# Tidying of the semaphore name table from which the block's five engine programs draw their semaphores

A Trainium2 kernel in raw Bass, reviewed for correctness before it was run.

## The reference

~~~python
import numpy as np
import jax
import jax.numpy as jnp
def _softmax(x, axis=-1):
    return jax.nn.softmax(x, axis=axis)
def _gelu(x):
    return jax.nn.gelu(x, approximate=True)
def _silu(x):
    return jax.nn.silu(x)
def _sigmoid(x):
    return jax.nn.sigmoid(x)
def _layernorm(x, axis=-1, eps=1e-05):
    m = jnp.mean(x, axis=axis, keepdims=True)
    v = jnp.var(x, axis=axis, keepdims=True)
    return (x - m) / jnp.sqrt(v + eps)
def _scatter_add(tgt, idx, src, axis=0):
    return tgt.at[idx].add(src)
def _segment_sum(src, seg, n):
    return jax.ops.segment_sum(src, seg, n)
kernel_name = 'mk_perceiver_d1_seqx_r2_d69334'
def setup_inputs(seed: int=0):
    np.random.seed(seed)
    _w = jnp.asarray
    def _rec_inputs():
        import jax
        import jax.numpy as jnp
        _rk = jax.random.key(seed)
        x = -0.0002928 + 1 * jax.random.normal(jax.random.fold_in(_rk, 1), (32, 32, 512), jnp.float32)
        _lenS = 32 - jax.random.randint(jax.random.fold_in(_rk, 7), (32,), 0, max(1, 32 // 4) + 1, jnp.int32)
        _lenS2 = 257 - jax.random.randint(jax.random.fold_in(_rk, 8), (32,), 0, max(1, 257 // 4) + 1, jnp.int32)
        _ctx_1024P = jax.random.normal(jax.random.fold_in(_rk, 11), (32, 16, 512), jnp.float32)
        _ctx_1024c = jax.random.dirichlet(jax.random.fold_in(_rk, 511), 0.3 * jnp.ones((16,), jnp.float32), (32, 257))
        _ctx_1024t = jnp.einsum('bsk,bkd->bsd', _ctx_1024c, _ctx_1024P)
        _ctx_1024t = _ctx_1024t * jax.lax.rsqrt(jnp.mean(jnp.square(_ctx_1024t)) + 1e-12) * 0.953939
        ctx_1024 = -1.39393e-06 + 0.999914 * (_ctx_1024t + 0.3 * jax.random.normal(jax.random.fold_in(_rk, 611), (32, 257, 512), jnp.float32))
        _validS = jnp.arange(32)[None, :] < _lenS[:, None]
        _validS2 = jnp.arange(257)[None, :] < _lenS2[:, None]
        _causal = jnp.tril(jnp.ones((32, 32), dtype=bool))
        mask_1x1xSxS2_ik0 = jnp.where(jnp.broadcast_to(_validS2[0:1, None, None, :], (1, 1, 32, 257)), 0, 1).astype(jnp.int32)
        return (x, ctx_1024, mask_1x1xSxS2_ik0)
    x, ctx_1024, mask_1x1xSxS2_ik0 = _rec_inputs()
    def _L0_xattn_setup():
        import jax, jax.numpy as jnp
        import numpy as np
        B, S, D, H = (2, 1024, 512, 16)
        DK = D // H
        key = jax.random.key(seed)
        ks = jax.random.split(key, 12)
        std = 1.0 / np.sqrt(D)
        inp = {'query': jax.random.normal(ks[0], (B, S, D), jnp.float32), 'key': jax.random.normal(ks[1], (B, S, D), jnp.float32), 'value': jax.random.normal(ks[2], (B, S, D), jnp.float32), 'mask': jnp.tril(jnp.ones((S, S), jnp.int32))[None, None, :, :], 'Wq': jax.random.normal(ks[3], (D, D), jnp.float32) * std, 'bq': jax.random.normal(ks[4], (D,), jnp.float32) * std, 'Wk': jax.random.normal(ks[5], (D, D), jnp.float32) * std, 'bk': jax.random.normal(ks[6], (D,), jnp.float32) * std, 'Wv': jax.random.normal(ks[7], (D, D), jnp.float32) * std, 'bv': jax.random.normal(ks[8], (D,), jnp.float32) * std, 'Wo': jax.random.normal(ks[9], (D, D), jnp.float32) * std, 'bo': jax.random.normal(ks[10], (D,), jnp.float32) * std}
        return inp
    _L0_xattn_all = _L0_xattn_setup()
    _L0_xattn_in = {k: v for k, v in _L0_xattn_all.items() if k in ('Wq', 'bq', 'Wk', 'bk', 'Wv', 'bv', 'Wo', 'bo')}
    del _L0_xattn_all
    def _L0_attn_setup():
        import jax, jax.numpy as jnp
        import numpy as np
        D = 512
        def _bind(a, b):
            return jnp.fft.irfft(jnp.fft.rfft(a, axis=-1) * jnp.fft.rfft(b, axis=-1), n=a.shape[-1], axis=-1)
        def _unbind(s, q):
            return jnp.fft.irfft(jnp.fft.rfft(s, axis=-1) * jnp.conj(jnp.fft.rfft(q, axis=-1)), n=q.shape[-1], axis=-1)
        key = jax.random.key(seed)
        ks = jax.random.split(key, 7)
        scale = 1.0 / np.sqrt(D)
        x = jax.random.normal(ks[0], (4, 2048, D), dtype=jnp.float32)
        Wq = jax.random.normal(ks[1], (D, D), dtype=jnp.float32) * scale
        Wk = jax.random.normal(ks[2], (D, D), dtype=jnp.float32) * scale
        Wv = jax.random.normal(ks[3], (D, D), dtype=jnp.float32) * scale
        bq = jnp.zeros((D,), jnp.float32)
        bk = jnp.zeros((D,), jnp.float32)
        bv = jnp.zeros((D,), jnp.float32)
        return {'x': x, 'Wq': Wq, 'bq': bq, 'Wk': Wk, 'bk': bk, 'Wv': Wv, 'bv': bv}
    _L0_attn_all = _L0_attn_setup()
    _L0_attn_in = {k: v for k, v in _L0_attn_all.items() if k in ('Wq', 'bq', 'Wk', 'bk', 'Wv', 'bv')}
    del _L0_attn_all
    def _L0_ffn_setup():
        import jax, jax.numpy as jnp
        import numpy as np
        D = 512
        H = 2048
        E = 8
        B, N = (2, 1024)
        key = jax.random.key(seed)
        ks = jax.random.split(key, 5)
        x = jax.random.normal(ks[0], (B, N, D), dtype=jnp.float32)
        W1 = jax.random.normal(ks[1], (E, D, H), dtype=jnp.float32) / np.sqrt(D)
        W2 = jax.random.normal(ks[2], (E, H, D), dtype=jnp.float32) / np.sqrt(H)
        Wg = jax.random.normal(ks[3], (D, E), dtype=jnp.float32) / np.sqrt(D)
        bg = jax.random.normal(ks[4], (E,), dtype=jnp.float32) * 0.01
        return {'x': x, 'W1': W1, 'W2': W2, 'Wg': Wg, 'bg': bg}
    _L0_ffn_all = _L0_ffn_setup()
    _L0_ffn_in = {k: v for k, v in _L0_ffn_all.items() if k in ('W1', 'W2', 'Wg', 'bg')}
    del _L0_ffn_all
    return {'x': x, 'ctx_1024': ctx_1024, 'mask_1x1xSxS2_ik0': mask_1x1xSxS2_ik0, 'L0_xattn_Wq': _L0_xattn_in['Wq'], 'L0_xattn_bq': _L0_xattn_in['bq'], 'L0_xattn_Wk': _L0_xattn_in['Wk'], 'L0_xattn_bk': _L0_xattn_in['bk'], 'L0_xattn_Wv': _L0_xattn_in['Wv'], 'L0_xattn_bv': _L0_xattn_in['bv'], 'L0_xattn_Wo': _L0_xattn_in['Wo'], 'L0_xattn_bo': _L0_xattn_in['bo'], 'L0_attn_Wq': _L0_attn_in['Wq'], 'L0_attn_bq': _L0_attn_in['bq'], 'L0_attn_Wk': _L0_attn_in['Wk'], 'L0_attn_bk': _L0_attn_in['bk'], 'L0_attn_Wv': _L0_attn_in['Wv'], 'L0_attn_bv': _L0_attn_in['bv'], 'L0_ffn_W1': _L0_ffn_in['W1'], 'L0_ffn_W2': _L0_ffn_in['W2'], 'L0_ffn_Wg': _L0_ffn_in['Wg'], 'L0_ffn_bg': _L0_ffn_in['bg']}
def reference(x, ctx_1024, mask_1x1xSxS2_ik0, L0_xattn_Wq, L0_xattn_bq, L0_xattn_Wk, L0_xattn_bk, L0_xattn_Wv, L0_xattn_bv, L0_xattn_Wo, L0_xattn_bo, L0_attn_Wq, L0_attn_bq, L0_attn_Wk, L0_attn_bk, L0_attn_Wv, L0_attn_bv, L0_ffn_W1, L0_ffn_W2, L0_ffn_Wg, L0_ffn_bg):
    import jax
    import jax.numpy as jnp
    def _L0_xattn_ref(query, key, value, mask, Wq, bq, Wk, bk, Wv, bv, Wo, bo):
        import jax, jax.numpy as jnp
        import numpy as np
        B, S, D, H = (2, 1024, 512, 16)
        DK = D // H
        b = query.shape[0]
        Q = query @ Wq.T + bq
        K = key @ Wk.T + bk
        V = value @ Wv.T + bv
        Q = Q.reshape(b, -1, H, DK).transpose(0, 2, 1, 3)
        K = K.reshape(b, -1, H, DK).transpose(0, 2, 1, 3)
        V = V.reshape(b, -1, H, DK).transpose(0, 2, 1, 3)
        scores = jnp.einsum('bhqd,bhkd->bhqk', Q, K) / jnp.sqrt(jnp.float32(DK))
        scores = jnp.where(mask == 0, -jnp.inf, scores)
        weights = jax.nn.softmax(scores, axis=-1)
        attn = jnp.einsum('bhqk,bhkd->bhqd', weights, V)
        attn = attn.transpose(0, 2, 1, 3).reshape(b, -1, D)
        return attn @ Wo.T + bo
    def _L0_attn_ref(x, Wq, bq, Wk, bk, Wv, bv):
        import jax, jax.numpy as jnp
        import numpy as np
        D = 512
        def _bind(a, b):
            return jnp.fft.irfft(jnp.fft.rfft(a, axis=-1) * jnp.fft.rfft(b, axis=-1), n=a.shape[-1], axis=-1)
        def _unbind(s, q):
            return jnp.fft.irfft(jnp.fft.rfft(s, axis=-1) * jnp.conj(jnp.fft.rfft(q, axis=-1)), n=q.shape[-1], axis=-1)
        q = jnp.einsum('bsd,de->bse', x, Wq) + bq
        k = jnp.einsum('bsd,de->bse', x, Wk) + bk
        v = jnp.einsum('bsd,de->bse', x, Wv) + bv
        x_k = _bind(k, v)
        s = jnp.sum(x_k, axis=1, keepdims=True)
        out = _unbind(s, q)
        return out
    def _L0_ffn_ref(x, W1, W2, Wg, bg):
        import jax, jax.numpy as jnp
        import numpy as np
        D = 512
        H = 2048
        E = 8
        B, N = (2, 1024)
        b, n, d = x.shape
        e = Wg.shape[1]
        xf = x.reshape(b * n, d)
        logits = xf @ Wg + bg
        one_hot = jax.nn.one_hot(jnp.argmax(logits, axis=-1), e, dtype=x.dtype)
        h = jax.nn.gelu(jnp.einsum('td,edh->eth', xf, W1), approximate=True)
        y = jnp.einsum('eth,ehd->etd', h, W2)
        out = jnp.einsum('etd,te->td', y, one_hot)
        return out.reshape(b, n, d)
    x = x + _L0_xattn_ref(_layernorm(x, axis=-1), ctx_1024, ctx_1024, mask_1x1xSxS2_ik0, L0_xattn_Wq, L0_xattn_bq, L0_xattn_Wk, L0_xattn_bk, L0_xattn_Wv, L0_xattn_bv, L0_xattn_Wo, L0_xattn_bo)
    x = x + _L0_attn_ref(_layernorm(x, axis=-1), L0_attn_Wq, L0_attn_bq, L0_attn_Wk, L0_attn_bk, L0_attn_Wv, L0_attn_bv)
    x = x + _L0_ffn_ref(_layernorm(x, axis=-1), L0_ffn_W1, L0_ffn_W2, L0_ffn_Wg, L0_ffn_bg)
    return x
_drawn_inputs = setup_inputs
def setup_inputs(seed=0):
    import zlib
    import numpy as np
    out = dict(_drawn_inputs(seed))
    spreads = {'L0_attn_bq': (0.0, 0.1), 'L0_attn_bk': (0.0, 0.1), 'L0_attn_bv': (0.0, 0.1)}
    factors = {'L0_xattn_bk': 64.0,
     'L0_ffn_W1': 57.772,
     'L0_ffn_W2': 48.014,
     'L0_ffn_Wg': 51.044,
     'L0_ffn_bg': 64.0}
    for name, (base, spread) in spreads.items():
        noise = np.random.default_rng([zlib.crc32(name.encode()), seed]).standard_normal(out[name].shape)
        drawn = base * np.exp(spread * noise) if base else spread * noise
        out[name] = jnp.asarray(drawn.astype(out[name].dtype))
    for name, factor in factors.items():
        out[name] = (out[name] * factor).astype(out[name].dtype)
    return out
~~~

## The kernel before

This version passed the check below.

Parts that the change does not touch are left out, as marked.

~~~python
from contextlib import ExitStack
from itertools import count
import concourse.bass as bass
from concourse import mybir
F32 = mybir.dt.float32
F16 = mybir.dt.float16
I32 = mybir.dt.int32
U32 = mybir.dt.uint32
ALU = mybir.AluOpType
ACT = mybir.ActivationFunctionType
AX_X = mybir.AxisListType.X
P = 128
B, S, D = 32, 32, 512
L = 257
H = 16
DK = D // H
KC = D // P
HC = P // DK
T = B * S
NT = T // P
PB = 2
STEPS = B // PB
LM = 256
PAIRS = PB * KC
E, FF = 8, 2048
FC = FF // P
CAP = 160
CB = CAP - P
ROUNDS = -(-T // CAP)
PIECES = 8
NF = D // 2
HT = NT // 2
EPS = 1e-5
SX = 2.0 ** 8
SW = 2.0 ** 12
SK = 2.0 ** 6
SP_ = 2.0 ** 12
SF = 2.0 ** 8
SG = 2.0 ** 6
S2 = 2.0 ** 7
SH = 2.0 ** 3
NEG = -1e30
ISD = 1.0 / (float(DK) ** 0.5)
def perceiver_block(nc, i, out):
    ctx = ExitStack()
    with ctx:
        def sem(name):
            return ctx.enter_context(nc.semaphore(name))
        KB = 1024
        arena = ctx.enter_context(nc.sbuf_tensor("arena", [P, 204 * KB // 4], F32))
        banks = [ctx.enter_context(nc.psum_tensor(f"bank{n}", [P, 512], F32)) for n in range(8)]
        BA, BB, BC, BD, BE, BF, BG, BH = banks
        proj_banks = (BA, BB)
        TR_BANKS = (BE, BF, BG, BH)
        FOLD_BANKS = (BC, BA, BD, BB)
# ... lines 56 to 162 left out
        W_HALF = 4 * KB
        wt_off = 204 * KB - 7 * W_HALF
        assert wt_off >= xa.at
        spare_at = [wt_off, wt_off + 2 * W_HALF, wt_off + 4 * W_HALF]
        a_at = [wt_off + (1 + 2 * n) * W_HALF for n in range(3)]
        wt_stage = [view(a, [KC, D], F32) for a in a_at]
        wt_a = [view(a, [2, D], F32) for a in a_at]
        wt_b = [view(a + W_HALF, [2, D], F32) for a in a_at]
        wt_sum = [view(a, [2, D], F32) for a in spare_at]
        wt = [[[view(base + n * W_HALF // 2, [2, D], F16) for n in range(2)] for base in (a_at[k], spare_at[k])]
              for k in range(3)]
        xhat0 = view(wt_off, [NT, D], F32)
        wq_stage, wk_stage = ctx_stage
        wv_stage, wo_stage = wt_stage[2], view(p_off, [KC, D], F32)
        xhat1 = view(q_off, [NT, D], F32)
        ln1T = [[view(wk_off + (half * 2 + n) * 4 * KB, [KC, D], F16) for n in range(2)] for half in range(2)]
        fa = Region(stage_off, 204 * KB)
        dft_off = fa.at
        dft = [fa.take([2, 2, NF], F16) for _ in range(2)]
        idft = fa.take([KC, NF], F32)
        wf_off = fa.at
        wf = [[fa.take([KC, D], F16) for _ in range(2)] for _ in range(3)]
        assert fa.at <= kT_off
        spec_off = fa.at
        spec = [[fa.take([KC, D], F32) for _ in range(2)] for _ in range(3)]
        after_spec = fa.at
        prod = view(dft_off, [2, D], F32)
        PW = KC * 512
        PIECE = 8 * KB
        e_stage = [view((172 + 8 * n) * KB, [PW], F32) for n in range(4)]
        assert wo_off + 3 * PIECE <= dft_off and after_spec + PIECE <= 172 * KB
        piece_at = [wo_off, wo_off + PIECE, wo_off + 2 * PIECE, after_spec,
                    wf_off, wf_off + PIECE, wf_off + 2 * PIECE, dft_off]
        w_hl = [[view(at + n * PIECE // 2, [PW], F16) for n in range(2)] for at in piece_at]
        l2_f = xhat1
        l2_hl = [[view(wk_off + (half * 2 + n) * 4 * KB, [HT, D], F16) for n in range(2)] for half in range(2)]
        def l2_tile(n, t):
            return l2_hl[t // HT][n][:, t % HT]
        ea = Region(spec_off, after_spec)
        l2T = ea.take([NT, 2, KC, P], F16)
        hid_hl = [ea.take([FC, CAP], F16) for _ in range(2)]
        hid_f = [ea.take([2, CAP], F32) for _ in range(4)]
        xs = ea.take([KC, 2, CAP], F16)
        yT = ea.take([KC, CAP], F32)
        y_rows = [ea.take([D], F32), ea.take([D], F32, parts=CB)]
        x2_rows = [ea.take([D], F32), ea.take([D], F32, parts=CB)]
        names = """x_landed0 x_landed1 x_landed2 ident_landed consts_landed wq_landed wk_landed wv_landed wo_landed ctxl_landed bias_landed
        ctx_landed0 ctx_landed1 dft_landed idft_landed wt_landed0 wt_landed1 wt_landed2 ab_landed out_landed
        vlast_stored vl_landed
        ln_var ln_rstd ln_out tr_ps tr_hi tr_free w_hi w_lo bq_done q_ps q_f32 q_hi q_lo ctxl_split last_ps last_hi last_lo
        bias_ps bias_done x_biased proj_ps proj_hi proj_free split_hi split_lo s_ps s_free s_max s_neg exp_done
        sums_sc recip_done p_hi p_lo q_ready vl_ready pt_ps pt_dve pt_act pv_ps pv_hi pv_free att_copied
        wo_ps x1_done fold_ps fold_hi fold_free wt_sums ab_split abias_ps abias_done wt_hi wt_lo spec_ps spec_done
        products unbound irfft_ps x2_done chain_dve chain_pool pool_waits
        gate_landed l2_shift l2_normal x2_stored wg_split l2_hi l2_lo lt_ps lt_done logits_ps onehot_done rank_ps count_ps routed
        e_landed0 e_landed1 e_landed2 e_landed3 e_hi e_lo perm_done xs_ps xs_done h_ps gelu_done h_hi h_lo
        y_ps y_done yt_ps y_out ids_done rows_landed scattered shifted ranks_moved""".split()
        s = {n: sem(n) for n in names}
        def from_zero(count):
            return max(count, 0) if isinstance(count, int) else count
        def lnT_tile(n, t):
            return lnT[n][:, :, t * P:(t + 1) * P]
        def ln1T_tile(n, t):
            return ln1T[t // HT][n][:, :, t % HT * P:(t % HT + 1) * P]
        def hl_passes(a, b):
            return ((a[0], b[0]), (a[0], b[1]), (a[1], b[0]))
        block = ctx.enter_context(nc.Block())
        @block.sync
        def _(sp):
            sp.dma_start(x_tok[:, 0:2], i["x_t"][:, 0:2]).then_inc(s["x_landed0"], 16)
            sp.dma_start(x_tok[:, 2:HT], i["x_t"][:, 2:HT]).then_inc(s["x_landed1"], 16)
            sp.dma_start(ident, i["ident"]).then_inc(s["ident_landed"], 16)
            sp.dma_start(wq_stage, i["wq_t"]).then_inc(s["wq_landed"], 16)
            sp.dma_start(x_tok[:, HT:NT], i["x_t"][:, HT:NT]).then_inc(s["x_landed2"], 16)
            for src, dst in ((i["ident16"], ident16), (i["bq"], bq_col), (i["bk"], bk_col),
                             (i["bv"], bv_col), (i["diag"], diag[0:2 * PAIRS]),
                             (i["own_head"], own_head)):
                sp.dma_start(dst, src).then_inc(s["consts_landed"], 16)
            for g in range(HC):
                sp.dma_start(mask_int[g * S:(g + 1) * S], i["mask"]).then_inc(s["consts_landed"], 16)
            sp.dma_start(wk_stage, i["wk_t"]).then_inc(s["wk_landed"], 16)
            sp.dma_start(ctxl_stage, i["ctx_last"]).then_inc(s["ctxl_landed"], 16)
            sp.dma_start(wv_stage, i["wv_t"]).then_inc(s["wv_landed"], 16)
            sp.dma_start(ab_stage, i["ab"]).then_inc(s["ab_landed"], 16)
            sp.dma_start(bo_bc, i["bo"].partition_broadcast(P)).then_inc(s["bias_landed"], 16)
            sp.dma_start(wo_stage, i["wo_t"]).then_inc(s["wo_landed"], 16)
            sp.wait_ge(s["w_lo"], 1)
            sp.dma_start(ctx_stage[0], i["ctx_t"][0]).then_inc(s["ctx_landed0"], 16)
            sp.wait_ge(s["w_lo"], 2)
            sp.dma_start(ctx_stage[1], i["ctx_t"][1]).then_inc(s["ctx_landed1"], 16)
            sp.wait_ge(s["tr_ps"], NT)
            sp.wait_ge(s["w_lo"], 3)
            for n in range(3):
                sp.dma_start(wt_stage[n], i["awt"][n].rearrange("p k c d -> p (k c) d")).then_inc(s[f"wt_landed{n}"], 16)
            for src, dst in ((i["slot_iota"], slot_iota), (i["tri16"], tri16), (i["ones16"], ones16),
                             (i["wg"], wg_stage), (i["bg"].partition_broadcast(P), bg_bc),
                             (i["rank_order"], rank_order), (i["tok_ids"], tok_ids), (i["id_offset"], id_offset)):
                sp.dma_start(dst, src).then_inc(s["gate_landed"], 16)
            sp.wait_ge(s["last_lo"], 2)
            for n in range(2):
                sp.dma_start(i["vlast_dram"][n], vlast[n]).then_inc(s["vlast_stored"], 16)
            sp.wait_ge(s["vlast_stored"], 32)
            for rows, dst, n in ((0, 0, 0), (PAIRS, 0, 0), (0, 1, 1), (PAIRS, 1, 1)):
                sp.dma_start(vl_all[rows:rows + PAIRS, dst],
                             i["vlast_dram"][n].rearrange("(t b) (c x) -> (b c) t x", b=PB, c=KC)
                             ).then_inc(s["vl_landed"], 16)
            with sp.Fori(1, STEPS // PB) as k:
                for par in range(2):
                    st = k * 2 + par
                    sp.wait_ge(s["split_lo"], from_zero(st - 1))
                    sp.dma_start(ctx_stage[par], i["ctx_t"][bass.ds(st, 1)].rearrange("a p c t -> p (a c) t")
                                 ).then_inc(s[f"ctx_landed{par}"], 16)
            sp.wait_ge(s["split_lo"], STEPS)
            for n in range(2):
                sp.dma_start(dft[n], i["dft16"][n]).then_inc(s["dft_landed"], 16)
            sp.dma_start(idft, i["idft"]).then_inc(s["idft_landed"], 16)
            def load_piece(e, n, done):
                sp.wait_ge(s["e_lo"], done)
                src = i["w1"] if n < 4 else i["w2"]
                sp.dma_start(e_stage[n % 4], src[bass.ds(e * 4 + n % 4, 1)].rearrange("a p x -> p (a x)")
                             ).then_inc(s[f"e_landed{n % 4}"], 16)
            sp.wait_ge(s["fold_ps"], 3 * KC)
            sp.wait_ge(s["pv_free"], STEPS * PB)
            for n in range(PIECES):
                load_piece(0, n, from_zero(n - 3))
            sp.wait_ge(s["x2_done"], NT)
            sp.dma_start(i["x2_dram"].rearrange("(t p) d -> p t d", p=P), x_tok).then_inc(s["x2_stored"], 16)
            def rest_of_round(r):
                with sp.Fori(1, E) as e:
                    for n in range(PIECES):
                        load_piece(e, n, r * (E * PIECES) + e * PIECES + (n - 3))
            rest_of_round(0)
            sp.wait_ge(s["routed"], 1)
            with sp.If(sp.value_load(more_rounds[0:1, 0:1], min_val=0, max_val=1) > 0):
                with sp.Fori(1, ROUNDS) as r:
# ... lines 298 to 301 left out
        def _(pool):
            g = nc.gpsimd
            def power(n):
                ts = slice(LN_GROUPS[n][0], LN_GROUPS[n][-1] + 1)
                pool.wait_ge(s["ln_var"], n + 1)
                g.tensor_tensor(rstd[:, ts], var_eps[:, ts], minus_half[:, ts], ALU.pow).then_inc(s["ln_rstd"], 1)
            g.memset(minus_half, -0.5).then_inc(s["chain_pool"], 1)
            pool.wait_ge(s["chain_pool"], 1)
            power(0)
            power(1)
            for n in range(KC * 2):
                pool.wait_ge(s["q_f32"], n + 1)
                half, c = divmod(n, KC)
                g.tensor_copy(qT[0][:, c, half * D:(half + 1) * D], q_f[n % 2]).then_inc(s["q_hi"], 1)
            pool.wait_ge(s["q_lo"], KC * 2)
            pool.wait_ge(s["last_lo"], 1)
            def weight_sums(k):
                pool.wait_ge(s[f"wt_landed{k}"], 16)
                pool.wait_ge(s["wt_lo"], 2 * k)
                g.tensor_tensor(wt_sum[k], wt_a[k], wt_b[k], ALU.add).then_inc(s["wt_sums"], 1)
                pool.wait_ge(s["wt_sums"], 2 * k + 1)
                g.tensor_tensor(wt_b[k], wt_a[k], wt_b[k], ALU.subtract).then_inc(s["wt_sums"], 1)
            def step(st, cur=True, prev=True):
                if prev:
                    pool.wait_ge(s["vl_landed"], 64)
                    pool.wait_ge(s["pv_ps"], from_zero(st * 2 - 2))
                    pool.sem_inc(s["pool_waits"], 1)
                    g.tensor_copy(vl_cur, vl_all[:, :, bass.ds(st - 1, 1), :].rearrange("p h a x -> p h (a x)")
                                  ).then_inc(s["vl_ready"], 1)
                if cur:
                    pool.wait_ge(s["s_ps"], st * PAIRS)
                    pool.sem_inc(s["pool_waits"], 1)
                    for n in range(2):
                        for b in range(PB):
# ... lines 336 to 339 left out
                        last = g.tensor_copy(kT[n][:, :, :, LM], klast[n][:, :, bass.ds(st * PB, PB)])
                    last.then_inc(s["q_ready"], 1)
                if prev:
                    pool.wait_ge(s["pv_free"], st * 2)
                    pool.sem_inc(s["pool_waits"], 1)
                    for n in range(2):
                        last = g.tensor_copy(attT[n][:, :, bass.ds(st * (PB * S) - PB * S, PB * S)],
                                             att_st[n].rearrange("p c b q -> p c (b q)"))
                    last.then_inc(s["att_copied"], 1)
            step(0, prev=False)
            pool.wait_ge(s["bias_done"], 1)
            pool.wait_ge(s["ln_out"], NT)
            g.tensor_tensor(x_tok, x_tok, bias_tile.unsqueeze(1).broadcast_to((P, NT, D)), ALU.add
                            ).then_inc(s["x_biased"], 1)
            weight_sums(0)
            step(1)
# ... lines 356 to 362 left out
            step(STEPS, cur=False)
            def l2_lo(t):
                pool.wait_ge(s["l2_hi"], t + 1)
                g.tensor_tensor(l2_tile(1, t), l2_f[:, t, :], l2_tile(0, t), ALU.subtract).then_inc(s["l2_lo"], 1)
            for n in range(2, 5):
                power(n)
# ... lines 369 to 373 left out
            power(6)
            pool.wait_ge(s["x2_stored"], 16)
            out_rows = out.rearrange("b q d -> (b q) d")
            def scatter(n):
                pool.wait_ge(s["y_out"], n + 1)
                pool.sem_inc(s["pool_waits"], 1)
                for part in range(2):
                    g.indirect_dma_start(out=out_rows, out_offset=bass.IndirectOffsetOnAxis(
                                             ap=ids[part][:, 1:2].bitcast(U32), axis=0),
                                         in_=y_rows[part], in_offset=None, bounds_check=T - 1, oob_is_err=False
                                         ).then_inc(s["scattered"], 16)
            def expert(n, prev=True):
                for k in range(FC // 2):
                    pool.wait_ge(s["gelu_done"], n * 8 + k + 1)
                    pool.sem_inc(s["pool_waits"], 1)
                    g.tensor_scalar(hid_hl[0][:, 2 * k:2 * k + 2, :], hid_f[k % 4], SH, 1.0, ALU.mult, ALU.mult
                                    ).then_inc(s["h_hi"], 1)
                if prev:
                    scatter(n - 1)
                pool.wait_ge(s["shifted"], n + 1)
                pool.sem_inc(s["pool_waits"], 1)
                for part in range(2):
                    g.indirect_dma_start(out=x2_rows[part], out_offset=None, in_=i["x2_dram"],
                                         in_offset=bass.IndirectOffsetOnAxis(ap=ids[part][:, 0:1].bitcast(U32), axis=0)
                                         ).then_inc(s["rows_landed"], 16)
            def round_(r):
                expert(r * E, prev=False)
                with pool.Fori(1, E) as e:
                    expert(r * E + e)
                scatter(r * E + (E - 1))
                pool.wait_ge(s["scattered"], r * (32 * E) + 32 * E)
                pool.sem_inc(s["pool_waits"], 1)
            round_(0)
            pool.wait_ge(s["routed"], 1)
            with pool.If(pool.value_load(more_rounds[0:1, 0:1], min_val=0, max_val=1) > 0):
                with pool.Fori(1, ROUNDS) as r:
                    round_(r)
        @block.scalar
        def _(act):
# ... lines 413 to 415 left out
            def weight_hi(dst, src, landed):
                act.wait_ge(s[landed], 16)
                hi(dst[0], src, SW).then_inc(s["w_hi"], 1)
            def tokens_hi(dst, base, half):
                for t in range(half * HT, (half + 1) * HT):
                    act.wait_ge(s["tr_ps"], base + t + 1)
                    hi(dst(0, t), TR_BANKS[t % 4][:].rearrange("p (c x) -> p c x", c=KC), SX
                       ).then_inc(s["tr_hi"], 1)
            weight_hi(wq, wq_stage, "wq_landed")
            tokens_hi(lnT_tile, 0, 0)
            act.wait_ge(s["bq_done"], 1)
            for n in range(KC * 2):
                if n == 1:
                    weight_hi(wk, wk_stage, "wk_landed")
                if n == 3:
                    tokens_hi(lnT_tile, 0, 1)
                act.wait_ge(s["q_ps"], n + 1)
                act.wait_ge(s["q_lo"], from_zero(n - 1))
                c = n % KC
                a.activation(q_f[n % 2], (BC, BD)[n % 2][:], ACT.Identity, bias=bq_scaled[:, c:c + 1],
                             scale=1.0 / SW).then_inc(s["q_f32"], 1)
                if n == 4:
                    act.wait_ge(s["ctxl_landed"], 16)
                    hi(ctxl[0], ctxl_stage, SX).then_inc(s["ctxl_split"], 1)
                    act.wait_ge(s["ab_split"], 1)
                    hi(ab[0], ab_sd, SW).then_inc(s["ab_split"], 1)
                    weight_hi(wv, wv_stage, "wv_landed")
                if n == 5:
                    weight_hi(wo, wo_stage, "wo_landed")
                if n == 6:
                    act.wait_ge(s["ctx_landed0"], 16)
                    hi(ctx_hl[0][0], ctx_stage[0], SX).then_inc(s["split_hi"], 1)
            act.wait_ge(s["last_ps"], 1)
            hi(klast[0], BE[:, 0:KC * B].rearrange("p (c b) -> p c b", c=KC), SK / (SX * SW)).then_inc(s["last_hi"], 1)
            act.wait_ge(s["last_ps"], 2)
            hi(vlast[0], BF[0:B, :], 1.0 / SW).then_inc(s["last_hi"], 1)
            def mixing_weights_hi(k, n):
                act.wait_ge(s["wt_sums"], 2 * k + 2)
                if n == 1:
                    act.wait_ge(s["wt_lo"], 2 * k + 1)
                hi(wt[k][n][0], (wt_sum[k], wt_b[k])[n], SW).then_inc(s["wt_hi"], 1)
            def fold_hi(n):
                act.wait_ge(s["fold_ps"], n + 1)
                hi(wf[n // KC][0][:, n % KC, :], FOLD_BANKS[n % 4][:], SF / (SW * SW)).then_inc(s["fold_hi"], 1)
            def step(st, par, landed, cur=True, prev=True, nxt=True, mixing=None):
                n0 = st * 8
                def k_hi(c):
                    if cur:
                        act.wait_ge(s["proj_ps"], n0 + c + 1)
                        hi(kT[0][:, c, :, 0:LM], proj_banks[c % 2][:].rearrange("p (b x) -> p b x", b=PB),
                           SK / (SX * SW)).then_inc(s["proj_hi"], 1)
                    else:
                        fold_hi(2 * c)
                        fold_hi(2 * c + 1)
                def v_hi(t):
                    if cur:
                        act.wait_ge(s["proj_ps"], n0 + 5 + t)
                        hi(v_hl[0][:, t, :], proj_banks[t % 2][:], 1.0 / SW).then_inc(s["proj_hi"], 1)
                    else:
                        fold_hi(8 + t)
                def exp(m, b):
                    act.wait_ge(s["s_neg"], m * 2 + 1 + b)
                    for j in range(b * KC, b * KC + KC):
                        a.activation(sm[:, j, :], sm[:, j, :], ACT.Exp, bias=neg_max[:, j:j + 1],
                                     scale=ISD / (SX * SK), accum_out=score_sums[:, j:j + 1]
                                     ).then_inc(s["exp_done"], 1)
                def p_hi(m, b):
                    act.wait_ge(s["recip_done"], m * 2 + 1 + b)
                    for j in range(b * KC, b * KC + KC):
                        hi(p_hl[0][:, j, 0:L], sm[:, j, :], recip[:, j:j + 1]).then_inc(s["p_hi"], 1)
                def pt_copy(b):
                    act.wait_ge(s["pt_ps"], st * 5 - 5 + (2, 5)[b])
                    a.activation(pT[:, b, 1].rearrange("p h c x -> p (h c x)"), BF[:].bitcast(F16), ACT.Copy
                                 ).then_inc(s["pt_act"], 1)
                if prev:
                    exp(st - 1, 1)
# ... lines 492 to 497 left out
                if nxt:
                    act.wait_ge(s[f"ctx_landed{1 - par}"], landed)
                    hi(ctx_hl[1 - par][0], ctx_stage[1 - par], SX).then_inc(s["split_hi"], 1)
                k_hi(2)
                if prev:
# ... lines 503 to 506 left out
                if prev:
                    act.wait_ge(s["att_copied"], from_zero(st - 1))
                    for b in range(PB):
                        act.wait_ge(s["pv_ps"], st * 2 - 1 + b)
                        for r in range(HC):
                            rows = slice(r * DK, (r + 1) * DK)
                            last = hi(att_st[0][rows, :, b, :],
                                      (BG, BH)[b][rows, :].rearrange("p (c x) -> p c x", c=KC)[:, :, r * S:(r + 1) * S],
                                      1.0 / SP_)
                        last.then_inc(s["pv_hi"], 1)
                v_hi(0)
                if mixing is not None:
# ... lines 519 to 533 left out
            step(STEPS, 0, 0, cur=False, nxt=False)
            act.wait_ge(s["abias_ps"], 1)
            hi(dft_bias, BG[:, 0:KC * 4].rearrange("p (c m) -> p c m", c=KC), 1.0 / (SW * SW)).then_inc(s["abias_done"], 1)
            def piece_hi(n, k):
                act.wait_ge(s[f"e_landed{k % 4}"], n * 32 + (16 * (k // 4) + 16))
                hi(w_hl[k][0], e_stage[k % 4], SG if k < 4 else S2).then_inc(s["e_hi"], 1)
            tokens_hi(ln1T_tile, NT, 0)
            act.wait_ge(s["abias_done"], 1)
            def l2_split(t):
                if t in LN_GROUPS[5]:
                    act.wait_ge(s["l2_normal"], t - HT + 1)
                else:
                    act.wait_ge(s["ln_out"], 2 * NT + (t + 1 if t < HT else t - 1))
                hi(l2_tile(0, t), l2_f[:, t, :], 1.0).then_inc(s["l2_hi"], 1)
            def gate_transpose_out(t):
                act.wait_ge(s["lt_ps"], t + 1)
                a.activation(l2T[:, t].rearrange("p h c x -> p (h c x)"), (BG, BH)[t % 2][:].bitcast(F16), ACT.Copy
                             ).then_inc(s["lt_done"], 1)
            for n, (m, c, half) in enumerate(SPEC_ORDER):
                if n == 6:
                    tokens_hi(ln1T_tile, NT, 1)
                act.wait_ge(s["spec_ps"], n + 1)
                a.activation(spec[m][half][:, c, :], (BC, BD)[n % 2][:], ACT.Identity,
                             bias=dft_bias[:, c, m:m + 1], scale=1.0 / (SX * SF)).then_inc(s["spec_done"], 1)
                if n in EARLY_PIECES:
                    piece_hi(0, EARLY_PIECES.index(n))
                if n == 18:
                    act.wait_ge(s["gate_landed"], 16 * 8)
                    hi(wg_hl[0], wg_stage, SG).then_inc(s["wg_split"], 1)
                if n == 20:
                    for t in range(HT):
                        l2_split(t)
            act.wait_ge(s["unbound"], 2)
            for t in range(HT):
                gate_transpose_out(t)
            act.wait_ge(s["l2_shift"], 1)
            for t in LN_GROUPS[5]:
                a.activation(l2_f[:, t, :], x_tok[:, t, :], ACT.Identity, bias=shift[:, t:t + 1],
                             scale=rstd[:, t:t + 1]).then_inc(s["l2_normal"], 1)
                l2_split(t)
            act.wait_ge(s["unbound"], 4)
            gate_transpose_out(HT)
            l2_split(HT + 2)
# ... lines 577 to 582 left out
            def expert(n, nxt=True):
                for k in range(FC // 2):
                    act.wait_ge(s["h_ps"], n * 8 + k + 1)
                    act.wait_ge(s["h_lo"], from_zero(n * 8 + k - 3))
                    a.activation(hid_f[k % 4], proj_banks[k % 2][:, 0:2 * CAP].rearrange("p (c x) -> p c x", c=2),
                                 ACT.Gelu_apprx_tanh, scale=1.0 / (SX * SG)).then_inc(s["gelu_done"], 1)
                    if k == 1:
                        piece_hi(n, PIECES - 1)
# ... lines 591 to 594 left out
                for c in range(KC):
                    act.wait_ge(s["y_ps"], n * 4 + c + 1)
                    hi(yT[:, c, :], (BC, BD)[c % 2][:, 0:CAP], 1.0 / (S2 * SH)).then_inc(s["y_done"], 1)
                    if nxt and c < KC - 1:
                        piece_hi(n + 1, 4 + c)
# ... lines 600 to 604 left out
            experts(0)
            act.wait_ge(s["routed"], 1)
            with act.If(act.value_load(more_rounds[0:1, 0:1], min_val=0, max_val=1) > 0):
                with act.Fori(1, ROUNDS) as r:
# ... lines 609 to 612 left out
        def _(dve):
# ... lines 614 to 617 left out
            def variances(ts, scale=1.0):
# ... lines 619 to 622 left out
                v.tensor_scalar(var_eps[:, ts[0]:ts[-1] + 1], mean_var[:, ts[0]:ts[-1] + 1, 1], EPS, scale, ALU.add,
                                ALU.mult).then_inc(s["ln_var"], 1)
            def normalise(n, dst):
                dve.wait_ge(s["ln_rstd"], n + 1)
                for t in LN_GROUPS[n]:
                    v.tensor_scalar(dst[:, t, :], x_tok[:, t, :], mean_var[:, t, 0:1], rstd[:, t:t + 1],
                                    ALU.subtract, ALU.mult).then_inc(s["ln_out"], 1)
            def tokens_lo(dst, base, ts):
                for t in ts:
                    dve.wait_ge(s["tr_hi"], base + t + 1)
                    lo(dst(1, t), TR_BANKS[t % 4][:].rearrange("p (c x) -> p c x", c=KC), SX, dst(0, t)
                       ).then_inc(s["tr_free"], 1)
            def weight_lo(n, w, src):
                dve.wait_ge(s["w_hi"], n + 1)
                lo(w[1], src, SW, w[0]).then_inc(s["w_lo"], 1)
            def token_stats(half):
                for t in LN_GROUPS[half]:
# ... lines 640 to 646 left out
            weight_lo(0, wq, wq_stage)
            dve.wait_ge(s["consts_landed"], 16 * (6 + HC))
            v.tensor_scalar(bq_scaled, bq_col, SX, None, ALU.mult).then_inc(s["bq_done"], 1)
            tokens_lo(lnT_tile, 0, range(HT))
            token_stats(1)
# ... lines 652 to 658 left out
            def query_lo(n):
                half, c = divmod(n, KC)
                cols = slice(half * D, (half + 1) * D)
                dve.wait_ge(s["q_hi"], n + 1)
                v.tensor_tensor(qT[1][:, c, cols], q_f[n % 2], qT[0][:, c, cols], ALU.subtract).then_inc(s["q_lo"], 1)
            query_lo(0)
            query_lo(1)
# ... lines 666 to 671 left out
            lo(bv_bc[1], bv_all, SW, bv_bc[0])
            dve.wait_ge(s["ab_landed"], 16)
            v.tensor_tensor(ab_sd[:, 0], ab_stage[:, 0], ab_stage[:, 1], ALU.add)
            v.tensor_tensor(ab_sd[:, 1], ab_stage[:, 0], ab_stage[:, 1], ALU.subtract).then_inc(s["ab_split"], 1)
            query_lo(3)
            query_lo(4)
            dve.wait_ge(s["ctxl_split"], 1)
            lo(ctxl[1], ctxl_stage, SX, ctxl[0]).then_inc(s["ctxl_split"], 1)
            dve.wait_ge(s["ab_split"], 2)
            lo(ab[1], ab_sd, SW, ab[0]).then_inc(s["ab_split"], 1)
            weight_lo(2, wv, wv_stage)
            query_lo(5)
            weight_lo(3, wo, wo_stage)
            query_lo(6)
            dve.wait_ge(s["split_hi"], 1)
            lo(ctx_hl[0][1], ctx_stage[0], SX, ctx_hl[0][0]).then_inc(s["split_lo"], 1)
            query_lo(7)
            dve.wait_ge(s["last_hi"], 1)
            lo(klast[1], BE[:, 0:KC * B].rearrange("p (c b) -> p c b", c=KC), SK / (SX * SW), klast[0]
               ).then_inc(s["last_lo"], 1)
            dve.wait_ge(s["last_hi"], 2)
            lo(vlast[1], BF[0:B, :], 1.0 / SW, vlast[0]).then_inc(s["last_lo"], 1)
            dve.wait_ge(s["bias_landed"], 16)
            dve.wait_ge(s["bias_ps"], 1)
            v.scalar_tensor_tensor(bias_tile, BG[:], 1.0 / (SW * SW), bo_bc, ALU.mult, ALU.add
                                   ).then_inc(s["bias_done"], 1)
            def mixing_weights_lo(k, n):
                dve.wait_ge(s["wt_hi"], 2 * k + n + 1)
                lo(wt[k][n][1], (wt_sum[k], wt_b[k])[n], SW, wt[k][n][0]).then_inc(s["wt_lo"], 1)
            def fold_lo(n):
                dve.wait_ge(s["fold_hi"], n + 1)
                lo(wf[n // KC][1][:, n % KC, :], FOLD_BANKS[n % 4][:], SF / (SW * SW), wf[n // KC][0][:, n % KC, :]
                   ).then_inc(s["fold_free"], 1)
            def step(st, par, cur=True, prev=True, nxt=True, mixing=None):
                n0 = st * 8
                def k_lo(c):
                    if cur:
                        dve.wait_ge(s["proj_hi"], n0 + c + 1)
                        lo(kT[1][:, c, :, 0:LM], proj_banks[c % 2][:].rearrange("p (b x) -> p b x", b=PB),
                           SK / (SX * SW), kT[0][:, c, :, 0:LM]).then_inc(s["proj_free"], 1)
                    else:
                        fold_lo(2 * c)
                        fold_lo(2 * c + 1)
                def v_lo(t):
                    if cur:
                        dve.wait_ge(s["proj_hi"], n0 + 5 + t)
                        lo(v_hl[1][:, t, :], proj_banks[t % 2][:], 1.0 / SW, v_hl[0][:, t, :]
                           ).then_inc(s["proj_free"], 1)
                    else:
                        fold_lo(8 + t)
                def scores(j):
                    bank = (BC, BD)[j % 2]
                    dve.wait_ge(s["s_ps"], n0 + j + 1)
                    v.scalar_tensor_tensor(sm[:, j, :], bank[:, 0:L], bank[:, L:L + 1], mask_bias,
                                           ALU.add, ALU.add).then_inc(s["s_free"], 1)
                def maxima(b):
                    js = slice(b * KC, b * KC + KC)
                    dve.wait_ge(s["s_free"], n0 + 4 + 4 * b)
                    v.reduce_max(row_max[:, js], sm[:, js, :], AX_X).then_inc(s["s_max"], 1)
                    dve.wait_ge(s["s_max"], st * 2 + 1 + b)
                    v.tensor_scalar(neg_max[:, js], row_max[:, js], -ISD / (SX * SK), None, ALU.mult
                                    ).then_inc(s["s_neg"], 1)
                def reciprocals(m, b):
                    js = slice(b * KC, b * KC + KC)
                    dve.wait_ge(s["exp_done"], m * 8 + 4 + 4 * b)
                    v.tensor_scalar(sums_scaled[:, js], score_sums[:, js], 1.0 / SP_, None, ALU.mult
                                    ).then_inc(s["sums_sc"], 1)
                    dve.wait_ge(s["sums_sc"], m * 2 + 1 + b)
                    v.reciprocal(recip[:, js], sums_scaled[:, js]).then_inc(s["recip_done"], 1)
                def p_lo(m, b):
                    for j in range(b * KC, b * KC + KC):
                        dve.wait_ge(s["p_hi"], m * 8 + 1 + j)
                        v.scalar_tensor_tensor(p_hl[1][:, j, 0:L], sm[:, j, :], recip[:, j:j + 1],
                                               p_hl[0][:, j, 0:L], ALU.mult, ALU.subtract
# ... lines 746 to 1349 left out
SPEC_ORDER = [(m, 2 * a + r, h) for h in range(2) for a in range(2) for m in (1, 2, 0) for r in range(2)]
EARLY_PIECES = (1, 7, 13, 19)
LN_GROUPS = [range(HT), range(HT, NT)] * 2 + [range(HT), range(HT, HT + 2), range(HT + 2, NT)]
def host_constants():
# ... lines 1354 to 1368 left out
    return {
# ... lines 1370 to 1374 left out
        "slot_iota": np.tile(np.arange(1, CAP + 1, dtype=np.float32), (P, 1)),
        "tri16": np.triu(np.ones((P, P), np.float16), 1),
        "ones16": np.ones((P, P), np.float16),
        "rank_order": np.tile(np.arange(E, 0, -1, dtype=np.float32), (P, 1)),
        "tok_ids": np.stack([np.arange(T), np.arange(T) - 2 * T], 1).reshape(NT, P, 2).swapaxes(0, 1).astype(np.float16),
        "id_offset": np.tile(np.array([0, 2 * T], np.float32), (P, 1)),
        "diag": np.tile(np.eye(PAIRS, dtype=np.float32), (2, 1)),
# ... lines 1382 to 1408 left out
def kernel(**inputs):
# ... lines 1410 to 1414 left out
    i = {n: nc.dram_tensor(f"in_{n}", a.shape, mybir.dt.from_np(a.dtype), kind="ExternalInput").ap()
         for n, a in arrays.items()}
    i["vlast_dram"] = nc.dram_tensor("vlast_dram", (2, B, D), F16, kind="Internal").ap()
    i["x2_dram"] = nc.dram_tensor("x2_dram", (T, D), F32, kind="Internal").ap()
    out = nc.dram_tensor("out", (B, S, D), F32, kind="ExternalOutput").ap()
# ... lines 1420 to 1423 left out
~~~

## The change

The change tidies the string from which all semaphores of the kernel are created. The names are rewrapped to an even width in their old order. The entry `out_landed` is dropped, since the final output rows are now written by the Pool engine's scatter and tracked by `scattered`. No instruction, wait, increment or buffer is meant to change.

~~~diff
--- before.py
+++ after.py
@@ -205,19 +205,19 @@
         xs = ea.take([KC, 2, CAP], F16)
         yT = ea.take([KC, CAP], F32)
         y_rows = [ea.take([D], F32), ea.take([D], F32, parts=CB)]
         x2_rows = [ea.take([D], F32), ea.take([D], F32, parts=CB)]
-        names = """x_landed0 x_landed1 x_landed2 ident_landed consts_landed wq_landed wk_landed wv_landed wo_landed ctxl_landed bias_landed
-        ctx_landed0 ctx_landed1 dft_landed idft_landed wt_landed0 wt_landed1 wt_landed2 ab_landed out_landed
-        vlast_stored vl_landed
-        ln_var ln_rstd ln_out tr_ps tr_hi tr_free w_hi w_lo bq_done q_ps q_f32 q_hi q_lo ctxl_split last_ps last_hi last_lo
-        bias_ps bias_done x_biased proj_ps proj_hi proj_free split_hi split_lo s_ps s_free s_max s_neg exp_done
-        sums_sc recip_done p_hi p_lo q_ready vl_ready pt_ps pt_dve pt_act pv_ps pv_hi pv_free att_copied
-        wo_ps x1_done fold_ps fold_hi fold_free wt_sums ab_split abias_ps abias_done wt_hi wt_lo spec_ps spec_done
-        products unbound irfft_ps x2_done chain_dve chain_pool pool_waits
-        gate_landed l2_shift l2_normal x2_stored wg_split l2_hi l2_lo lt_ps lt_done logits_ps onehot_done rank_ps count_ps routed
-        e_landed0 e_landed1 e_landed2 e_landed3 e_hi e_lo perm_done xs_ps xs_done h_ps gelu_done h_hi h_lo
-        y_ps y_done yt_ps y_out ids_done rows_landed scattered shifted ranks_moved""".split()
+        names = """x_landed0 x_landed1 x_landed2 ident_landed consts_landed wq_landed wk_landed wv_landed wo_landed
+        ctxl_landed bias_landed ctx_landed0 ctx_landed1 dft_landed idft_landed wt_landed0 wt_landed1
+        wt_landed2 ab_landed vlast_stored vl_landed ln_var ln_rstd ln_out tr_ps tr_hi tr_free w_hi w_lo
+        bq_done q_ps q_f32 q_hi q_lo ctxl_split last_ps last_hi last_lo bias_ps bias_done x_biased proj_ps
+        proj_hi proj_free split_hi split_lo s_ps s_free s_max s_neg exp_done sums_sc recip_done p_hi p_lo
+        q_ready vl_ready pt_ps pt_dve pt_act pv_ps pv_hi pv_free att_copied wo_ps x1_done fold_ps fold_hi
+        fold_free wt_sums ab_split abias_ps abias_done wt_hi wt_lo spec_ps spec_done products unbound
+        irfft_ps x2_done chain_dve chain_pool pool_waits gate_landed l2_shift l2_normal x2_stored wg_split
+        l2_hi l2_lo lt_ps lt_done logits_ps onehot_done rank_ps count_ps routed e_landed0 e_landed1
+        e_landed2 e_landed3 e_hi e_lo perm_done xs_ps xs_done h_ps gelu_done h_hi h_lo y_ps y_done yt_ps
+        y_out ids_done rows_landed scattered shifted ranks_moved""".split()
         s = {n: sem(n) for n in names}
         def from_zero(count):
             return max(count, 0) if isinstance(count, int) else count
         def lnT_tile(n, t):
~~~

## The check

The check is the build for the chip, then a run in the instruction-level simulator with its race detector on. The run must end, and the outputs must be finite and agree with the reference within bounds. The ways it can end:

A. it passes
B. a data race: two accesses to the same memory (SBUF, PSUM or DRAM) that nothing orders, a PSUM bank conflict among them
C. a semaphore race: a wait that different increments can meet, or an increment or clear that is not ordered with a wait and can change what the wait sees
D. deadlock or hang: instructions wait on each other for ever, whether the build finds the cycle, the simulator stops, or the run times out
E. NaN or inf turns up in an output or on the way
F. wrong values: finite, but they differ from the reference by more than the check allows
G. a read of memory that was never written or still holds another tile's data, or an access out of bounds
H. the build refuses the kernel: no space, an operand or instruction that the hardware rules do not allow, or a check of the builder such as low-precision accumulation
I. the chip stops the program with an error

## The review, before the run

**What the edit touches.** Only the string assigned to `names` differs. It feeds `s = {n: sem(n) for n in names}`. Semaphores are looked up by name, never by position, so wrapping alone cannot change a wait or an increment. The risks are a name lost, two names fused at a line break, a duplicate, or a dropped name that is still used.

**Names compared one by one.** The old string has 11 lines holding 11, 9, 2, 17, 13, 13, 13, 7, 14, 13 and 9 names, 121 in all. The new one holds 120. Read in order, the two sequences are identical except that `ab_landed` is now followed directly by `vlast_stored`.
- The new line ends fall between whole words: `wo_landed`/`ctxl_landed`, `wt_landed1`/`wt_landed2`, `w_lo`/`bq_done`, `proj_ps`/`proj_hi`, `p_lo`/`q_ready`, `fold_hi`/`fold_free`, `unbound`/`irfft_ps`, `wg_split`/`l2_hi`, `e_landed1`/`e_landed2`, `yt_ps`/`y_out`.
- `.split()` takes any whitespace, so indentation and newlines are harmless.
- No name occurs twice, so no semaphore is created and then overwritten in the dictionary.

**Names built by f-strings.** `f"wt_landed{n}"` needs 0 to 2, `f"ctx_landed{par}"` needs 0 and 1, and `f"e_landed{n % 4}"` needs 0 to 3. The `x_landed0` to `x_landed2` entries also remain. All are in the new list.

**Is `out_landed` still used?** A surviving lookup would raise a KeyError while the kernel is built. No visible line names it. By its name it would be raised by a DMA into `out`.
- On the sync engine, the store of the residual goes to `i["x2_dram"]` and raises `x2_stored`. The only gap, lines 298 to 301, must close the body of `with sp.Fori(1, ROUNDS) as r:` and carry the Pool decorator.
- On Pool, `out_rows` is written by `scatter`, whose DMAs end in `.then_inc(s["scattered"], 16)`.
- The visible parts of the scalar program issue no DMA.
- The hidden tail of the vector program and the tensor program are compute streams. They have no evident reason to wait on an output store.
- An executed wait on it for more than 0, without any increment, would have hung the earlier version, which passed.

**Does the kernel still wait for its output?** Each expert scatters two parts at 16 each, which is 32. Eight experts give 256 per round. `pool.wait_ge(s["scattered"], r * (32 * E) + 32 * E)` waits for 256(r + 1), the exact count after round r. Completion of the output never rested on the removed name.

**Semaphore numbering and budget.** Dropping one entry may move later semaphores to other hardware numbers. Nothing visible uses a raw number; every use goes through `s[...]`. The Trainium skill's overview gives 256 semaphores per NeuronCore, of which some are reserved, so 120 leaves more room than 121 did.

**Ordering, buffers, banks, numerics.** No wait, increment, view, bank, loop bound, scale or dtype is edited. The SBUF reuse (`e_stage`, `w_hl`, the `wt_*` overlays), the PSUM rotation and the fp16 high/low splits are the same as in the version that passed. A semaphore that no instruction raises or waits on orders nothing, so its removal opens no race and adds no hang.

**Least trusted place.** The omitted lines, mainly 746 to 1349, could hold a lookup of `out_landed`. That would fail at build, not at run time. The scatter path makes it unlikely, as does the fact that omitted code must work unmodified with the new table.

Chances: A 97%, B 0.3%, C 0.3%, D 0.3%, E 0.1%, F 0.3%, G 0.1%, H 1.5%, I 0.1%.

Forecast: A

## The result

The version passed the check.

## Why

The edit changes only the string behind `names`. It reaches the program through one line, `s = {n: sem(n) for n in names}`, and every visible wait and increment looks its semaphore up by name in `s`. Position in the string decides at most the order in which semaphores are created.

**No name was lost or fused.** The old list holds 121 names and the new one 120. Read in order they are the same, except that `ab_landed` is now followed by `vlast_stored`. Each new line ends between whole words, and `.split()` ignores the newlines and indentation. A fused pair such as `p_lo` and `q_ready` without a space would have removed both keys, and the first lookup of either would have raised a KeyError at build. Dropping the neighbour `vlast_stored` instead would have done the same at `.then_inc(s["vlast_stored"], 16)`.

**The built names are complete.** `f"wt_landed{n}"`, `f"ctx_landed{par}"` and `f"e_landed{n % 4}"` need three, two and four entries, and all nine are present. A plain text search for a full name would miss these uses, so deleting one of them as unused is an easy slip in an edit of this kind.

**The removed name was dead.** No visible line uses `out_landed`. The engine programs are Python run while the kernel is built, so a lookup reached in the omitted lines would have failed the build. The version passed, so no such lookup is reached. This leaves open text in a helper that is never called. Such text would have no effect.

**The output is still waited for.** The result is written by the indirect DMAs of `scatter`, each ending in `.then_inc(s["scattered"], 16)`. Two parts per expert and eight experts give 256 per round. `pool.wait_ge(s["scattered"], r * (32 * E) + 32 * E)` asks for 256 after round 0 and 256(r + 1) after round r. Had the final wait rested on the removed name, deleting it together with its uses could have let the next round start before the rows landed. No uses were deleted here.

**Everything else is as before.** No instruction, buffer, bank, scale or bound differs, and the earlier version passed the same check. A semaphore that nothing raises and nothing waits on orders no accesses, so its absence opens no race and leaves no wait unmet.

The evidence does not settle whether later semaphores received other hardware numbers. It also does not show whether the runs took the branch guarded by `more_rounds`, so the counts for r of 1 and above rest on the code alone.

## On a chip

The edit adds no instruction and no ordering, so by the code it gives a chip run nothing new to go wrong beyond what the earlier version already left open. If the allocator numbers semaphores in order of creation, those after the removed entry shift by one; no visible line uses a raw number, and the kernel now creates one semaphore fewer than the version that passed, out of the 256 per NeuronCore that the Trainium skill's architecture overview states, of which some are reserved. No chip run of either version is shown here.

## The review in hindsight

The forecast was right. The deciding step was comparing the two lists name by name and finding them "identical except that `ab_landed` is now followed directly by `vlast_stored`", together with checking the f-string lookups and the count of 256 on `scattered`.

One argument has a real flaw. In "Least trusted place" the review offers as support "the fact that omitted code must work unmodified with the new table". That assumes what was to be shown: the omitted code is unmodified, but whether it works with the new table was the open question.

The argument from the earlier pass is sound but narrow. It excludes an executed wait on `out_landed` for more than 0 that nothing raises. It does not exclude an increment that nothing waits for, or a matched pair, and either could have passed before and would have failed the build now. What carried weight there was the traced path of the output through `scatter`, and the review did give that.

## What to carry to other kernels

When a table of semaphore names is rewrapped or pruned, compare old and new as sequences of whole words, then check each lookup, including names assembled by f-strings that a text search misses. For a removed name, find which semaphore really tracks the transfer it seems to describe, and count that one's increments against its final wait. If lookups go by name only, each name looked up is still a whole word of the table and the removed entry has no use, the order and wrapping of the table do not change which increments a wait counts.
